# A change to a kernel

A Trainium2 kernel in Tile for eight cores. Each change is traced through the code before it is run; then its result is given, and at the end why.

## The inputs

From the reference program:

~~~python
kernel_name = 'mk_xattn_ffn_d1_seqx_r4_336b1c'
~~~

The reference program's inputs, by name, type and shape, before any split over the cores:

~~~text
x: bfloat16 [8, 256, 256]
ctx_1024: bfloat16 [8, 256, 256]
L0_xattn_W_q: bfloat16 [256, 256]
L0_xattn_W_k: bfloat16 [256, 256]
L0_xattn_W_v: bfloat16 [256, 256]
L0_xattn_b_v: bfloat16 [256]
L0_xattn_W_o: bfloat16 [256, 256]
L0_xattn_b_o: bfloat16 [256]
L0_ffn_wg: bfloat16 [256, 8]
L0_ffn_w1: bfloat16 [8, 256, 1024]
L0_ffn_b1: bfloat16 [8, 1024]
L0_ffn_w2: bfloat16 [8, 1024, 256]
L0_ffn_b2: bfloat16 [8, 256]
~~~

## The kernel

This version passes the check below.

~~~python
import contextlib
import numpy as np
import ml_dtypes
import concourse.bass as bass
from concourse import mybir
BF = mybir.dt.bfloat16
F32 = mybir.dt.float32
ALU = mybir.AluOpType
ACT = mybir.ActivationFunctionType
AX = mybir.AxisListType
R8 = ("core_a", "core_b", "hbm")
NEG = -1.0e30
C_ID, C_N0, C_N1, C_T0, C_T1, C_US, C_ON, C_IO, C_END = 0, 128, 256, 384, 512, 640, 768, 896, 1152
def input_shard_spec():
    return {"x": (R8, None, None), "ctx_1024": (R8, None, None)}
def _tables():
    p = np.arange(128)[:, None]
    f = np.arange(128)[None, :]
    c = np.zeros((128, C_END), np.float32)
    c[:, C_ID:C_ID + 128] = p == f
    strict = np.where(f < p, 0.0, NEG)
    first = strict.copy()
    first[0, 0] = 0.0
    c[:, C_N0:C_N0 + 128] = first
    c[:, C_N1:C_N1 + 128] = strict
    c[:, C_T0:C_T0 + 128] = first.T
    c[:, C_T1:C_T1 + 128] = strict.T
    c[:, C_US:C_US + 128] = p < f
    c[:, C_ON:C_ON + 128] = 1.0
    c[:, C_IO:C_IO + 256] = np.arange(256)[None, :] - 256.0
    rank = np.zeros((8, 128, 16), np.float32)
    for r in range(8):
        rank[r, :, :r] = 1.0
    rank[:, :, 8] = -(p[:, 0] % 32 == 16).astype(np.float32)
    rank[:, :, 9] = 1e-5
    return c.astype(ml_dtypes.bfloat16), rank
def kernel(tc, ins, outs):
    nc = tc.nc
    out = outs[0]
    V, S, G, T = nc.vector, nc.scalar, nc.gpsimd, nc.tensor
    ctab, rtab = _tables()
    ctab = nc.inline_tensor(ctab, "ctab")
    rtab = nc.inline_tensor(rtab, "rtab")
    with contextlib.ExitStack() as es:
        cp = es.enter_context(tc.tile_pool(name="consts", bufs=1))
        wp = es.enter_context(tc.tile_pool(name="weights", bufs=1))
        ap = es.enter_context(tc.tile_pool(name="acts", bufs=1))
        tp = es.enter_context(tc.tile_pool(name="tmp", bufs=2))
        ps = es.enter_context(tc.tile_pool(name="ps", bufs=1, space=bass.MemoryType.PSUM))
        def big(name, shape=(128, 1024), dt=F32):
            return ps.tile(list(shape), dt, tag="w", bufs=3, name=name)
        def one(name, shape=(128, 512), dt=F32):
            return ps.tile(list(shape), dt, tag="q", bufs=2, name=name)
        S.preload_act_table_set("natural_log_exp_and_others")
        zz = cp.tile([128, 512], BF, name="zz")
        wqp = wp.tile([128, 2, 16, 32], BF, name="wqp")
        wkp = wp.tile([128, 2, 16, 32], BF, name="wkp")
        V.memset(zz[:], 0.0)
        G.memset(wkp[:], 0.0)
        V.memset(wqp[:], 0.0)
        warm = big("warm")
        for i in range(8):
            T.matmul(warm[:, 0:512], lhsT=zz[:, 0:128], rhs=zz[:], start=True, stop=True)
        x_sb = ap.tile([128, 2, 256], BF, name="x_sb")
        c_sb = ap.tile([128, 2, 256], BF, name="c_sb")
        ct = cp.tile([128, C_END], BF, name="ct")
        wraw = {n: wp.tile([128, 2, 256], BF, name="w" + n) for n in "qkvo"}
        ld = lambda n: ins["L0_xattn_W_" + n][:, :].rearrange("(k p) f -> p k f", p=128)
        rt = cp.tile([128, 16], F32, name="rt")
        brow = cp.tile([1, 2, 256], BF, name="brow")
        nc.sync.dma_start(out=x_sb[:], in_=ins["x"][0].rearrange("(a p) d -> p a d", p=128))
        nc.scalar.dma_start(out=c_sb[:], in_=ins["ctx_1024"][0].rearrange("(a p) d -> p a d", p=128))
        nc.sync.dma_start(out=ct[:], in_=ctab[:, :])
        nc.scalar.dma_start(out=wraw["k"][:], in_=ld("k"))
        nc.sync.dma_start(out=wraw["q"][:], in_=ld("q"))
        pid = nc.sync.partition_id()
        nc.sync.dma_start(out=rt[:], in_=rtab[bass.ds(pid, 1), :, :].rearrange("o p r -> (o p) r"))
        nc.sync.dma_start(out=wraw["v"][:], in_=ld("v"))
        nc.sync.dma_start(out=brow[:, 0, :], in_=ins["L0_xattn_b_v"][:].unsqueeze(0))
        nc.sync.dma_start(out=brow[:, 1, :], in_=ins["L0_xattn_b_o"][:].unsqueeze(0))
        nc.sync.dma_start(out=wraw["o"][:], in_=ld("o"))
        wg = wp.tile([128, 2, 8], BF, name="wg")
        nc.sync.dma_start(out=wg[:], in_=ins["L0_ffn_wg"][:, :].rearrange("(k p) e -> p k e", p=128))
        b1raw = cp.tile([64, 128], BF, name="b1raw")
        nc.sync.dma_start(out=b1raw[:], in_=ins["L0_ffn_b1"][:, :].rearrange("e (t p) -> (e t) p", p=128))
        b2sb = cp.tile([8, 256], BF, name="b2sb")
        nc.sync.dma_start(out=b2sb[:], in_=ins["L0_ffn_b2"][:, :])
        w1, w2 = [], []
        for e in range(8):
            a = wp.tile([128, 2, 1024], BF, name=f"w1_{e}")
            b = wp.tile([128, 8, 256], BF, name=f"w2_{e}")
            nc.sync.dma_start(out=a[:], in_=ins["L0_ffn_w1"][e].rearrange("(k p) h -> p k h", p=128))
            nc.sync.dma_start(out=b[:], in_=ins["L0_ffn_w2"][e].rearrange("(k p) h -> p k h", p=128))
            w1.append(a)
            w2.append(b)
        ident = ct[:, C_ID:C_ID + 128]
        ones = ct[:, C_ON:C_ON + 128]
        ustrict = ct[:, C_US:C_US + 128]
        krow, eps = rt[:, 8:9], rt[:, 9:10]
        def mask4(c):
            return ct[:, c:c + 128].unsqueeze(1).to_broadcast([128, 4, 128])
        S.copy(out=wkp[:, :, :, 0:16], in_=wraw["k"][:].rearrange("p k (h c) -> p k h c", c=16))
        G.tensor_scalar(out=wqp[:, :, :, 0:16], in0=wraw["q"][:].rearrange("p k (h c) -> p k h c", c=16), scalar1=0.25, scalar2=None, op0=ALU.mult)
        mpad = ap.tile([128, 2, 16, 32], BF, name="mpad")
        G.memset(mpad[:], 0.0)
        va = ap.tile([128, 2, 16, 17], BF, name="va")
        G.memset(va[:, :, :, 16:17], 1.0)
        mskp = ap.tile([128, 2, 2, 8], BF, name="mskp")
        G.memset(mskp[:], 0.0)
        def ln_tile(src, dst, t, nm, eng):
            st = tp.tile([128, 6], F32, name=f"st{nm}{t}", tag="st")
            mv = tp.tile([128, 2], F32, name=f"mv{nm}{t}", tag="mv")
            rs = tp.tile([128, 1], F32, name=f"rs{nm}{t}", tag="rs")
            V.bn_stats(out=st[:], in_=src[:, t, :])
            V.bn_aggr(out=mv[:], in_=st[:])
            S.activation(out=rs[:], in_=mv[:, 1:2], func=ACT.Ln, bias=eps)
            S.activation(out=rs[:], in_=rs[:], func=ACT.Exp, scale=-0.5)
            eng.tensor_scalar(out=dst[:, t, :], in0=src[:, t, :], scalar1=mv[:, 0:1], scalar2=rs[:], op0=ALU.subtract, op1=ALU.mult)
        def transp_t(src, dst, t, eng, nm):
            w = big(f"tp{nm}{t}", (128, 2, 128), BF)
            for k in range(2):
                T.transpose(w[:, k, :], src[:, t, k * 128:(k + 1) * 128], ident)
            eng(dst[:, :, t * 128:(t + 1) * 128], w[:])
        vcopy = lambda o, i: V.tensor_copy(out=o, in_=i)
        scopy = lambda o, i: S.copy(out=o, in_=i)
        cT = ap.tile([128, 2, 256], BF, name="cT")
        xT = ap.tile([128, 2, 256], BF, name="xT")
        xn = ap.tile([128, 2, 256], BF, name="xn")
        for t in range(2):
            transp_t(c_sb, cT, t, scopy, "c")
        for t in range(2):
            ln_tile(x_sb, xn, t, "1", V)
        kps = big("kps")
        kb = ap.tile([128, 4, 256], BF, name="kb")
        for q in range(4):
            for k in range(2):
                T.matmul(kps[:, q * 256:(q + 1) * 256], lhsT=wkp[:, k, 4 * q:4 * q + 4, :].rearrange("p h c -> p (h c)"), rhs=cT[:, k, :], start=(k == 0), stop=(k == 1))
        for hf in range(2):
            S.activation(out=kb[:, 2 * hf:2 * hf + 2, :].rearrange("p q t -> p (q t)"), in_=kps[:, hf * 512:(hf + 1) * 512], func=ACT.Identity, bias=krow)
        for t in range(2):
            transp_t(xn, xT, t, vcopy, "x")
        qps = [one(f"qps{i}", (128, 2, 256)) for i in range(2)]
        qb = ap.tile([128, 4, 256], BF, name="qb")
        for q in range(4):
            for k in range(2):
                T.matmul(qps[q // 2][:, q % 2, :], lhsT=wqp[:, k, 4 * q:4 * q + 4, :].rearrange("p h c -> p (h c)"), rhs=xT[:, k, :], start=(k == 0 and q % 2 == 0), stop=(k == 1), skip_group_check=True)
        for i in range(2):
            V.tensor_copy(out=qb[:, 2 * i:2 * i + 2, :], in_=qps[i][:])
        vps = big("vps")
        for t in range(2):
            o = vps[:, t * 256:(t + 1) * 256]
            T.matmul(o, lhsT=ones[0:1, :], rhs=brow[:, 0, :], start=True, stop=False)
            for k in range(2):
                T.matmul(o, lhsT=cT[:, k, t * 128:(t + 1) * 128], rhs=wraw["v"][:, k, :], start=False, stop=(k == 1))
        S.copy(out=va[:, :, :, 0:16], in_=vps[:, 0:512].rearrange("p (t h c) -> p t h c", t=2, c=16))
        def scores(nm, lhs, rhs, lt, rt_, jp, mask):
            sp = big(nm)
            for q in range(4):
                for j2 in range(2):
                    j = 2 * jp + j2
                    o = j2 * 512 + q * 128
                    T.matmul(sp[:, o:o + 128], lhsT=lhs[32 * j:32 * j + 32, q, lt * 128:(lt + 1) * 128], rhs=rhs[32 * j:32 * j + 32, q, rt_ * 128:(rt_ + 1) * 128], start=(q == 0 or mask is None), stop=(mask is None), skip_group_check=True)
            if mask is not None:
                for j2 in range(2):
                    T.matmul(sp[:, j2 * 512:(j2 + 1) * 512], lhsT=ident, rhs=mask4(mask), start=False, stop=True, skip_group_check=True)
            return sp
        mx4 = mpad[:].rearrange("p t (q j) c -> p t j q c", j=4)
        mtmp = ap.tile([128, 2, 2, 2, 4], F32, name="mtmp")
        qb2 = ap.tile([128, 4, 256], BF, name="qb2")
        pT = ap.tile([128, 3, 16, 128], BF, name="pT")
        def rmax(dst, sp):
            V.tensor_reduce(out=dst, in_=sp[:].rearrange("p (j q i) -> p j q i", j=2, q=4), axis=AX.X, op=ALU.max)
        def addmax(t, jp, eng):
            P = slice(64 * jp, 64 * jp + 64)
            for q in range(4):
                T.matmul(qps[q // 2][P, q % 2, t * 128:(t + 1) * 128], lhsT=mpad[:, t, 4 * q + 2 * jp:4 * q + 2 * jp + 2, :].rearrange("p h c -> p (h c)"), rhs=ident, start=False, stop=True, skip_group_check=True)
            for i in range(2):
                eng(qb2[P, 2 * i:2 * i + 2, t * 128:(t + 1) * 128], qps[i][P, :, t * 128:(t + 1) * 128])
        def expo(sp, blk, jp):
            S.activation(out=pT[:, blk].rearrange("p (q j) i -> p j q i", j=4)[:, 2 * jp:2 * jp + 2], in_=sp[:].rearrange("p (j q i) -> p j q i", j=2, q=4), func=ACT.Exp)
        def smax1(jp):
            for jt in range(2):
                rmax(mtmp[:, jp, jt], scores(f"s1_{jp}{jt}", qb, kb, 1, jt, jp, C_N1 if jt else None))
            V.tensor_tensor(out=mx4[:, 1, 2 * jp:2 * jp + 2, :, 16], in0=mtmp[:, jp, 0], in1=mtmp[:, jp, 1], op=ALU.max)
        def smax0(jp):
            rmax(mx4[:, 0, 2 * jp:2 * jp + 2, :, 16], scores(f"s0_{jp}", qb, kb, 0, 0, jp, C_N0))
        def sexp1(jp):
            expo(scores(f"t1_{jp}", kb, qb2, 0, 1, jp, None), 1, jp)
            expo(scores(f"t2_{jp}", kb, qb2, 1, 1, jp, C_T1), 2, jp)
        def sexp0(jp):
            expo(scores(f"t0_{jp}", kb, qb2, 0, 0, jp, C_T0), 0, jp)
        smax1(0)
        addmax(1, 0, scopy)
        smax1(1)
        sexp1(0)
        addmax(1, 1, scopy)
        smax0(0)
        sexp1(1)
        addmax(0, 0, scopy)
        smax0(1)
        sexp0(0)
        addmax(0, 1, vcopy)
        sexp0(1)
        b1T = cp.tile([128, 64], F32, name="b1T")
        acc = ap.tile([128, 2, 256], F32, name="acc")
        x2 = ap.tile([128, 2, 256], BF, name="x2")
        x2T = ap.tile([128, 2, 256], BF, name="x2T")
        at = ap.tile([128, 2, 256], BF, name="at")
        aT = ap.tile([128, 2, 256], BF, name="aT")
        rden = ap.tile([128, 2, 16], F32, name="rden")
        lg = ap.tile([128, 2, 8], F32, name="lg")
        mx = ap.tile([128, 2, 8], F32, name="mx")
        for t in (1, 0):
            avp = one(f"avp{t}")
            for j in range(4):
                for q in range(4):
                    h = 4 * q + j
                    o = avp[:, h * 17:h * 17 + 17]
                    if t == 0:
                        T.matmul(o, lhsT=pT[:, 0, h, :], rhs=va[:, 0, h, :], start=True, stop=True)
                    else:
                        T.matmul(o, lhsT=pT[:, 1, h, :], rhs=va[:, 0, h, :], start=True, stop=False)
                        T.matmul(o, lhsT=pT[:, 2, h, :], rhs=va[:, 1, h, :], start=False, stop=True)
            av4 = avp[:, 0:272].rearrange("p (h c) -> p h c", c=17)
            V.reciprocal(out=rden[:, t, :], in_=av4[:, :, 16])
            V.tensor_tensor(out=at[:, t].rearrange("p (h c) -> p h c", c=16), in0=av4[:, :, 0:16], in1=rden[:, t, :].unsqueeze(2).to_broadcast([128, 16, 16]), op=ALU.mult)
            transp_t(at, aT, t, scopy, "a")
            op_ = one(f"op{t}", (128, 256))
            T.matmul(op_[:], lhsT=ones[0:1, :], rhs=brow[:, 1, :], start=True, stop=False)
            for k in range(2):
                T.matmul(op_[:], lhsT=aT[:, k, t * 128:(t + 1) * 128], rhs=wraw["o"][:, k, :], start=False, stop=(k == 1))
            V.tensor_tensor(out=acc[:, t], in0=op_[:], in1=x_sb[:, t], op=ALU.add)
            ln_tile(acc, x2, t, "2", V)
            transp_t(x2, x2T, t, vcopy, "y")
            lps = one(f"lps{t}", (128, 8))
            for k in range(2):
                T.matmul(lps[:], lhsT=x2T[:, k, t * 128:(t + 1) * 128], rhs=wg[:, k, :], start=(k == 0), stop=(k == 1))
            V.tensor_copy(out=lg[:, t], in_=lps[:])
            V.max(out=mx[:, t, :], in_=lg[:, t, :])
        bp = big("bp", (128, 64), BF)
        T.transpose(bp[:], b1raw[:], ident[0:64, 0:64])
        S.copy(out=b1T[:], in_=bp[:])
        m12 = ap.tile([128, 2, 8], BF, name="m12")
        msk = ap.tile([128, 2, 2, 8], BF, name="msk")
        V.tensor_tensor(out=m12[:], in0=lg[:], in1=mx[:, :, 1:2].to_broadcast([128, 2, 8]), op=ALU.is_ge)
        cps = big("cps")
        T.matmul(cps[:, 0:16], lhsT=ustrict, rhs=m12[:].rearrange("p t e -> p (t e)"), start=True, stop=False)
        G.tensor_copy(out=mskp[:, 0, 1, :], in_=m12[:, 0, :])
        T.matmul(cps[:, 0:16], lhsT=ones, rhs=mskp[:, 0].rearrange("p t e -> p (t e)"), start=False, stop=True)
        lsel = ap.tile([128, 2, 8], F32, name="lsel")
        V.scalar_tensor_tensor(out=lsel[:], in0=m12[:], scalar=-256.0, in1=cps[:, 0:16].rearrange("p (t e) -> p t e", t=2), op0=ALU.mult, op1=ALU.add)
        pe_ = ap.tile([128, 2, 8, 128], BF, name="pe_")
        for e in range(8):
            for t in range(2):
                V.tensor_scalar(out=pe_[:, t, e, :], in0=ct[:, C_IO:C_IO + 128], scalar1=lsel[:, t, e:e + 1], scalar2=None, op0=ALU.is_equal)
        xd = ap.tile([128, 8, 2, 128], BF, name="xd")
        for eg in range(2):
            dps = big(f"dps{eg}")
            for m in range(2):
                for t in range(2):
                    T.matmul(dps[:, m * 512:(m + 1) * 512], lhsT=x2[:, t, m * 128:(m + 1) * 128], rhs=pe_[:, t, 4 * eg:4 * eg + 4, :].rearrange("p e s -> p (e s)"), start=(t == 0), stop=(t == 1))
            (scopy if eg else vcopy)(xd[:, 4 * eg:4 * eg + 4].rearrange("p e m s -> p m e s"), dps[:].rearrange("p (m e s) -> p m e s", m=2, e=4))
        V.tensor_tensor(out=msk[:, 0], in0=lg[:], in1=mx[:, :, 0:1].to_broadcast([128, 2, 8]), op=ALU.is_ge)
        V.tensor_tensor(out=msk[:, 1], in0=m12[:], in1=msk[:, 0], op=ALU.subtract)
        G.tensor_copy(out=mskp[:, :, 1, :], in_=msk[:, :, 0, :])
        df = ap.tile([128, 2], F32, name="df")
        V.tensor_tensor(out=df[:], in0=mx[:, :, 1], in1=mx[:, :, 0], op=ALU.subtract)
        rr = ap.tile([128, 2, 2], F32, name="rr")
        S.activation(out=rr[:, 1, :], in_=df[:], func=ACT.Exp)
        g1 = ap.tile([128, 2, 2], F32, name="g1")
        V.tensor_scalar(out=rr[:, 0, :], in0=rr[:, 1, :], scalar1=1.0, scalar2=None, op0=ALU.add)
        V.reciprocal(out=g1[:, 0, :], in_=rr[:, 0, :])
        V.tensor_tensor(out=g1[:, 1, :], in0=g1[:, 0, :], in1=rr[:, 1, :], op=ALU.mult)
        cps2 = one("cps2")
        for t in range(2):
            T.matmul(cps2[:, 0:16], lhsT=ones, rhs=msk[:, :, t, :], start=(t == 0), stop=(t == 1))
        cnt = ap.tile([128, 16], F32, name="cnt")
        V.tensor_copy(out=cnt[:], in_=cps2[:, 0:16])
        call = ap.tile([128, 8, 16], F32, name="call")
        with tc.collective(replica_groups=[list(range(8))], shared_outs=[call[:]], sems=1) as cc:
            (recv,) = cc.sems
            inc = cc.remote_dma_broadcast_einops(call[:], cnt[:], remote_sem=recv, repeat="R p f -> S p R f")
            cc.wait_inc(recv, inc, acquire=[call[:]])
        cps3 = one("cps3")
        T.matmul(cps3[:, 0:32], lhsT=ustrict, rhs=msk[:].rearrange("p k t e -> p (k t e)"), start=True, stop=False)
        T.matmul(cps3[:, 0:32], lhsT=ones, rhs=mskp[:].rearrange("p k t e -> p (k t e)"), start=False, stop=True)
        lp = ap.tile([128, 2, 2, 8], F32, name="lp")
        V.tensor_copy(out=lp[:], in_=cps3[:, 0:32].rearrange("p (k t e) -> p k t e", k=2, t=2))
        cw = ap.tile([128, 8, 16], F32, name="cw")
        G.tensor_tensor(out=cw[:], in0=call[:], in1=rt[:, 0:8].unsqueeze(2).to_broadcast([128, 8, 16]), op=ALU.mult)
        base = ap.tile([128, 16], F32, name="base")
        V.tensor_reduce(out=base[:], in_=cw[:].rearrange("p r c -> p c r"), axis=AX.X, op=ALU.add)
        tot = ap.tile([128, 8], F32, name="tot")
        V.tensor_reduce(out=tot[:], in_=call[:, :, 0:8].rearrange("p r c -> p c r"), axis=AX.X, op=ALU.add)
        G.tensor_tensor(out=base[:, 8:16], in0=base[:, 8:16], in1=tot[:], op=ALU.add)
        vld = ap.tile([128, 2, 2, 8], F32, name="vld")
        G.tensor_tensor(out=vld[:], in0=lp[:], in1=base[:].rearrange("p (k e) -> p k e", k=2).unsqueeze(2).to_broadcast([128, 2, 2, 8]), op=ALU.add)
        V.scalar_tensor_tensor(out=vld[:], in0=vld[:], scalar=512.0, in1=msk[:], op0=ALU.is_lt, op1=ALU.mult)
        G.tensor_tensor(out=vld[:], in0=vld[:], in1=g1[:].unsqueeze(3).to_broadcast([128, 2, 2, 8]), op=ALU.mult)
        gate = ap.tile([128, 2, 8], BF, name="gate")
        G.tensor_tensor(out=gate[:], in0=vld[:, 0], in1=vld[:, 1], op=ALU.add)
        ptb = ap.tile([128, 2, 8, 128], BF, name="ptb")
        for t in range(2):
            pps = big(f"pps{t}", (128, 8, 128), BF)
            for e in range(8):
                T.transpose(pps[:, e, :], pe_[:, t, e, :], ident)
            vcopy(ptb[:, t], pps[:])
        gps = big("gps", (128, 512))
        for e in range(8):
            for t in range(2):
                T.matmul(gps[:, e:e + 1], lhsT=pe_[:, t, e, :], rhs=gate[:, t, e:e + 1], start=(t == 0), stop=(t == 1))
        gs = ap.tile([128, 8], F32, name="gs")
        V.tensor_copy(out=gs[:], in_=gps[:, 0:8])
        gtp = big("gtp", (8, 2, 128), BF)
        for t in range(2):
            T.transpose(gtp[:, t, :], gate[:, t, :], ident)
        gT = ap.tile([8, 2, 128], BF, name="gT")
        V.tensor_copy(out=gT[:], in_=gtp[:])
        comb = one("comb", (128, 2, 256))
        for t in range(2):
            T.matmul(comb[:, t, :], lhsT=gT[:, t, :], rhs=b2sb[:], start=(t == 0), stop=False, skip_group_check=True)
        for e in range(8):
            hps = big(f"h{e}")
            hT = tp.tile([128, 8, 128], BF, name=f"hT{e}", tag="hT")
            for ht in range(8):
                for k in range(2):
                    T.matmul(hps[:, ht * 128:(ht + 1) * 128], lhsT=w1[e][:, k, ht * 128:(ht + 1) * 128], rhs=xd[:, e, k, :], start=(k == 0), stop=(k == 1))
            for ht in range(8):
                bias = b1T[:, e * 8 + ht:e * 8 + ht + 1]
                o, i = hT[:, ht, :], hps[:, ht * 128:(ht + 1) * 128]
                if ht < 4:
                    S.activation(out=o, in_=i, func=ACT.Relu, bias=bias)
                else:
                    V.tensor_scalar(out=o, in0=i, scalar1=bias, scalar2=0.0, op0=ALU.add, op1=ALU.max)
            yps = one(f"y{e}", (128, 256))
            for ht in range(8):
                T.matmul(yps[:], lhsT=hT[:, ht, :], rhs=w2[e][:, ht, :], start=(ht == 0), stop=(ht == 7))
            ysb = tp.tile([128, 256], BF, name=f"ysb{e}", tag="ysb")
            S.activation(out=ysb[:], in_=yps[:], func=ACT.Copy, scale=gs[:, e:e + 1])
            for t in range(2):
                T.matmul(comb[:, t, :], lhsT=ptb[:, t, e, :], rhs=ysb[:], start=False, stop=(e == 7), skip_group_check=True)
        fin = ap.tile([128, 2, 256], BF, name="fin")
        every = ap.tile([128, 8, 512], BF, name="every")
        V.tensor_tensor(out=fin[:], in0=comb[:], in1=acc[:], op=ALU.add)
        with tc.collective(replica_groups=[list(range(8))], shared_outs=[every[:]], sems=1) as cc:
            (recv,) = cc.sems
            inc = cc.remote_dma_broadcast_einops(every[:], fin[:].rearrange("p t d -> p (t d)"), remote_sem=recv, repeat="R p f -> S p R f")
            cc.wait_inc(recv, inc, acquire=[every[:]])
        for r in range(8):
            (nc.sync if r % 2 else nc.scalar).dma_start(out=out[r].rearrange("(a p) d -> p a d", p=128), in_=every[:, r].rearrange("p (a d) -> p a d", a=2))
~~~

## The check

Each version is built for the chip and then run in the instruction-level simulator with its race detector on. The run must end, and the outputs must be finite and agree with the reference within bounds. A version can fail by a data race, a semaphore race, a deadlock, NaN or inf, wrong values, a read of memory that it has not written, or a refusal by the build. The simulator fills memory that was never written with NaN and refuses most reads of bytes that still belong to an earlier tile. Tile gives a tile its slot at its first write; tiles of one tag take their slots in the order in which the code first writes them, while other ready work may be reordered; a deadlock over slots is found when the kernel is built. The race detector takes semaphore waits and drains, with what follows from them, as order. Queue order serves between TensorE's matmuls and transposes, except in the row-tile case below; on another engine it does not order a compute instruction's write after an earlier compute instruction's read, whatever the distance. It also counts as data races, when nothing orders them, two engines on one PSUM bank and 32-partition quadrant, reads included; two matmuls from different row tiles of one tiling mode into one bank and quadrant; and two Pool instructions in which different Q7 cores both read or both write the same 16 partitions, the cores being counted from each operand's start partition. A wait on an engine's compute instruction covers its earlier compute instructions. Most reads of SBUF or PSUM bytes last written under another tensor's name are refused, padding included.

## Change 1, to the kernel above

~~~diff
--- before.py
+++ after.py
@@ -5,12 +5,15 @@
 from concourse import mybir
 BF = mybir.dt.bfloat16
 F32 = mybir.dt.float32
+I32 = mybir.dt.int32
+U32 = mybir.dt.uint32
+ET = mybir.EngineType
 ALU = mybir.AluOpType
 ACT = mybir.ActivationFunctionType
 AX = mybir.AxisListType
 R8 = ("core_a", "core_b", "hbm")
 NEG = -1.0e30
-C_ID, C_N0, C_N1, C_T0, C_T1, C_US, C_ON, C_IO, C_END = 0, 128, 256, 384, 512, 640, 768, 896, 1152
+C_ID, C_N0, C_N1, C_T0, C_T1, C_US, C_ON, C_IO, C_E8, C_END = 0, 128, 256, 384, 512, 640, 768, 896, 1408, 1416
 def input_shard_spec():
     return {"x": (R8, None, None), "ctx_1024": (R8, None, None)}
 def _tables():
@@ -27,7 +30,8 @@
     c[:, C_T1:C_T1 + 128] = strict.T
     c[:, C_US:C_US + 128] = p < f
     c[:, C_ON:C_ON + 128] = 1.0
-    c[:, C_IO:C_IO + 256] = np.arange(256)[None, :] - 256.0
+    c[:, C_IO:C_IO + 512] = np.arange(512)[None, :] - 256.0
+    c[:, C_E8:C_E8 + 8] = np.arange(8)[None, :]
     rank = np.zeros((8, 128, 16), np.float32)
     for r in range(8):
         rank[r, :, :r] = 1.0
@@ -46,7 +50,8 @@
         wp = es.enter_context(tc.tile_pool(name="weights", bufs=1))
         ap = es.enter_context(tc.tile_pool(name="acts", bufs=1))
         tp = es.enter_context(tc.tile_pool(name="tmp", bufs=2))
-        ps = es.enter_context(tc.tile_pool(name="ps", bufs=1, space=bass.MemoryType.PSUM))
+        ps1 = contextlib.ExitStack()
+        ps = ps1.enter_context(tc.tile_pool(name="ps", bufs=1, space=bass.MemoryType.PSUM))
         def big(name, shape=(128, 1024), dt=F32):
             return ps.tile(list(shape), dt, tag="w", bufs=3, name=name)
         def one(name, shape=(128, 512), dt=F32):
@@ -210,6 +215,7 @@
         rden = ap.tile([128, 2, 16], F32, name="rden")
         lg = ap.tile([128, 2, 8], F32, name="lg")
         mx = ap.tile([128, 2, 8], F32, name="mx")
+        idx = ap.tile([128, 2, 8], U32, name="idx")
         for t in (1, 0):
             avp = one(f"avp{t}")
             for j in range(4):
@@ -237,32 +243,80 @@
                 T.matmul(lps[:], lhsT=x2T[:, k, t * 128:(t + 1) * 128], rhs=wg[:, k, :], start=(k == 0), stop=(k == 1))
             V.tensor_copy(out=lg[:, t], in_=lps[:])
             V.max(out=mx[:, t, :], in_=lg[:, t, :])
+            V.max_index(out=idx[:, t, :], in_max=mx[:, t, :], in_values=lg[:, t, :])
         bp = big("bp", (128, 64), BF)
         T.transpose(bp[:], b1raw[:], ident[0:64, 0:64])
         S.copy(out=b1T[:], in_=bp[:])
+        b2p = one("b2p", (128, 2, 8), BF)
+        for m in range(2):
+            T.transpose(b2p[:, m, :], b2sb[:, m * 128:(m + 1) * 128], ident[0:8, 0:8])
+        b2T = cp.tile([128, 2, 8], F32, name="b2T")
+        V.tensor_copy(out=b2T[:], in_=b2p[:])
+        ps1.close()
+        ps = es.enter_context(tc.tile_pool(name="ps2", bufs=1, space=bass.MemoryType.PSUM))
+        def bank(name, tag, bufs, shape=(128, 2, 256), dt=F32):
+            return ps.tile(list(shape), dt, tag=tag, bufs=bufs, name=name)
+        yy = [bank(f"y{i}", f"y{i}", 1) for i in range(2)]
+        for y in yy:
+            V.memset(y[:], 0.0)
+        e8 = ct[:, C_E8:C_E8 + 8].unsqueeze(1).unsqueeze(1).to_broadcast([128, 2, 2, 8])
+        i4 = idx[:, :, 0:2].rearrange("p t k -> p k t").unsqueeze(3).to_broadcast([128, 2, 2, 8])
+        msk = ap.tile([128, 2, 2, 8], BF, name="msk")
         m12 = ap.tile([128, 2, 8], BF, name="m12")
-        msk = ap.tile([128, 2, 2, 8], BF, name="msk")
-        V.tensor_tensor(out=m12[:], in0=lg[:], in1=mx[:, :, 1:2].to_broadcast([128, 2, 8]), op=ALU.is_ge)
-        cps = big("cps")
-        T.matmul(cps[:, 0:16], lhsT=ustrict, rhs=m12[:].rearrange("p t e -> p (t e)"), start=True, stop=False)
+        cum = ap.tile([128, 2, 2, 8], BF, name="cum")
+        idf = ap.tile([128, 2, 2], F32, name="idf")
+        V.tensor_copy(out=idf[:], in_=idx[:, :, 0:2].rearrange("p t k -> p k t"))
+        i4 = idf[:].unsqueeze(3).to_broadcast([128, 2, 2, 8])
+        V.tensor_tensor(out=msk[:], in0=e8, in1=i4, op=ALU.is_equal)
+        V.tensor_tensor(out=m12[:], in0=msk[:, 0], in1=msk[:, 1], op=ALU.add)
         G.tensor_copy(out=mskp[:, 0, 1, :], in_=m12[:, 0, :])
-        T.matmul(cps[:, 0:16], lhsT=ones, rhs=mskp[:, 0].rearrange("p t e -> p (t e)"), start=False, stop=True)
+        V.tensor_tensor(out=cum[:], in0=e8, in1=i4, op=ALU.is_gt)
+        G.tensor_copy(out=mskp[:, 1, 1, :], in_=msk[:, 1, 0, :])
+        mskq = ap.tile([128, 2, 8], BF, name="mskq")
+        G.memset(mskq[:, 0, :], 0.0)
+        G.tensor_copy(out=mskq[:, 1, :], in_=msk[:, 0, 0, :])
+        ra = bank("ra", "d", 2, (128, 512))
+        cb = bank("cb", "d", 2, (128, 512))
+        for t in range(2):
+            T.matmul(cb[:, 0:8], lhsT=ones, rhs=m12[:, t, :], start=(t == 0), stop=(t == 1))
+        T.matmul(ra[:, 0:16], lhsT=ustrict, rhs=m12[:].rearrange("p t e -> p (t e)"), start=True, stop=False)
+        T.matmul(ra[:, 0:16], lhsT=ones, rhs=mskp[:, 0].rearrange("p t e -> p (t e)"), start=False, stop=True)
+        ni = ap.tile([1, 16], I32, name="ni")
+        V.tensor_scalar(out=ni[:, 0:8], in0=cb[0:1, 0:8], scalar1=1.0, scalar2=None, op0=ALU.max)
         lsel = ap.tile([128, 2, 8], F32, name="lsel")
-        V.scalar_tensor_tensor(out=lsel[:], in0=m12[:], scalar=-256.0, in1=cps[:, 0:16].rearrange("p (t e) -> p t e", t=2), op0=ALU.mult, op1=ALU.add)
-        pe_ = ap.tile([128, 2, 8, 128], BF, name="pe_")
-        for e in range(8):
+        V.scalar_tensor_tensor(out=lsel[:], in0=m12[:], scalar=-256.0, in1=ra[:, 0:16].rearrange("p (t e) -> p t e", t=2), op0=ALU.mult, op1=ALU.add)
+        why = "counts and prefix sums of the 512 local assignments"
+        for eng, et in ((T, ET.PE), (V, ET.DVE), (S, ET.Activation)):
+            _, nv = nc.values_load_multi_w_load_instructions(ni[0:1, 0:8], [et], min_val=1, max_val=256, skip_runtime_bounds_check_because=why)
+            for g in range(2):
+                eng.move_shape([eng.shape_register(4 * g + i) for i in range(4)], [[(1, nv[4 * g + i])] for i in range(4)])
+            if et != ET.PE:
+                for g in range(2):
+                    eng.move_shape([eng.shape_register(8 + 4 * g + i) for i in range(4)], [[(1, nv[4 * g + i]), (256, 2)] for i in range(4)])
+        for k in range(2):
             for t in range(2):
-                V.tensor_scalar(out=pe_[:, t, e, :], in0=ct[:, C_IO:C_IO + 128], scalar1=lsel[:, t, e:e + 1], scalar2=None, op0=ALU.is_equal)
-        xd = ap.tile([128, 8, 2, 128], BF, name="xd")
-        for eg in range(2):
-            dps = big(f"dps{eg}")
-            for m in range(2):
-                for t in range(2):
-                    T.matmul(dps[:, m * 512:(m + 1) * 512], lhsT=x2[:, t, m * 128:(m + 1) * 128], rhs=pe_[:, t, 4 * eg:4 * eg + 4, :].rearrange("p e s -> p (e s)"), start=(t == 0), stop=(t == 1))
-            (scopy if eg else vcopy)(xd[:, 4 * eg:4 * eg + 4].rearrange("p e m s -> p m e s"), dps[:].rearrange("p (m e s) -> p m e s", m=2, e=4))
-        V.tensor_tensor(out=msk[:, 0], in0=lg[:], in1=mx[:, :, 0:1].to_broadcast([128, 2, 8]), op=ALU.is_ge)
-        V.tensor_tensor(out=msk[:, 1], in0=m12[:], in1=msk[:, 0], op=ALU.subtract)
-        G.tensor_copy(out=mskp[:, :, 1, :], in_=msk[:, :, 0, :])
+                T.matmul(cb[:, 8:16], lhsT=ones, rhs=cum[:, k, t, :], start=(k == 0 and t == 0), stop=(k == 1 and t == 1))
+        for t in range(2):
+            T.matmul(cb[:, 16:32], lhsT=ones, rhs=msk[:, :, t, :], start=(t == 0), stop=(t == 1))
+        T.matmul(ra[:, 16:32], lhsT=ustrict, rhs=msk[:, 0].rearrange("p t e -> p (t e)"), start=True, stop=False)
+        T.matmul(ra[:, 16:32], lhsT=ones, rhs=mskq[:].rearrange("p t e -> p (t e)"), start=False, stop=True)
+        T.matmul(ra[:, 32:48], lhsT=ustrict, rhs=msk[:, 1].rearrange("p t e -> p (t e)"), start=True, stop=False)
+        T.matmul(ra[:, 32:48], lhsT=ones, rhs=mskp[:, 1].rearrange("p t e -> p (t e)"), start=False, stop=True)
+        offc = ap.tile([128, 24], F32, name="offc")
+        V.tensor_copy(out=offc[:], in_=cb[:, 8:32])
+        V.tensor_copy(out=ni[:, 8:16], in_=cb[0:1, 8:16])
+        offv = {}
+        for eng, et in ((V, ET.DVE), (S, ET.Activation)):
+            _, offv[et] = nc.values_load_multi_w_load_instructions(ni[0:1, 8:16], [et], min_val=0, max_val=512, skip_runtime_bounds_check_because=why)
+        cnt = ap.tile([128, 16], F32, name="cnt")
+        G.tensor_copy(out=cnt[:], in_=offc[:, 8:24])
+        call = ap.tile([128, 8, 16], F32, name="call")
+        with tc.collective(replica_groups=[list(range(8))], shared_outs=[call[:]], sems=1) as cc:
+            (recv,) = cc.sems
+            inc = cc.remote_dma_broadcast_einops(call[:], cnt[:], remote_sem=recv, repeat="R p f -> S p R f")
+            cc.wait_inc(recv, inc, acquire=[call[:]])
+        lp = ap.tile([128, 2, 2, 8], F32, name="lp")
+        V.tensor_copy(out=lp[:], in_=ra[:, 16:48].rearrange("p (k t e) -> p k t e", k=2, t=2))
         df = ap.tile([128, 2], F32, name="df")
         V.tensor_tensor(out=df[:], in0=mx[:, :, 1], in1=mx[:, :, 0], op=ALU.subtract)
         rr = ap.tile([128, 2, 2], F32, name="rr")
@@ -271,74 +325,101 @@
         V.tensor_scalar(out=rr[:, 0, :], in0=rr[:, 1, :], scalar1=1.0, scalar2=None, op0=ALU.add)
         V.reciprocal(out=g1[:, 0, :], in_=rr[:, 0, :])
         V.tensor_tensor(out=g1[:, 1, :], in0=g1[:, 0, :], in1=rr[:, 1, :], op=ALU.mult)
-        cps2 = one("cps2")
-        for t in range(2):
-            T.matmul(cps2[:, 0:16], lhsT=ones, rhs=msk[:, :, t, :], start=(t == 0), stop=(t == 1))
-        cnt = ap.tile([128, 16], F32, name="cnt")
-        V.tensor_copy(out=cnt[:], in_=cps2[:, 0:16])
-        call = ap.tile([128, 8, 16], F32, name="call")
-        with tc.collective(replica_groups=[list(range(8))], shared_outs=[call[:]], sems=1) as cc:
-            (recv,) = cc.sems
-            inc = cc.remote_dma_broadcast_einops(call[:], cnt[:], remote_sem=recv, repeat="R p f -> S p R f")
-            cc.wait_inc(recv, inc, acquire=[call[:]])
-        cps3 = one("cps3")
-        T.matmul(cps3[:, 0:32], lhsT=ustrict, rhs=msk[:].rearrange("p k t e -> p (k t e)"), start=True, stop=False)
-        T.matmul(cps3[:, 0:32], lhsT=ones, rhs=mskp[:].rearrange("p k t e -> p (k t e)"), start=False, stop=True)
-        lp = ap.tile([128, 2, 2, 8], F32, name="lp")
-        V.tensor_copy(out=lp[:], in_=cps3[:, 0:32].rearrange("p (k t e) -> p k t e", k=2, t=2))
+        prod = ap.tile([128, 2, 2, 2, 8], F32, name="prod")
+        ro = ap.tile([128, 2, 8], F32, name="ro")
+        G.tensor_tensor(out=ro[:], in0=lsel[:], in1=offc[:, 0:8].unsqueeze(1).to_broadcast([128, 2, 8]), op=ALU.add)
+        G.tensor_tensor(out=prod[:, 0], in0=msk[:], in1=ro[:].unsqueeze(1).to_broadcast([128, 2, 2, 8]), op=ALU.mult)
+        slot = ap.tile([128, 2, 2, 2], F32, name="slot")
+        V.tensor_reduce(out=slot[:, 0], in_=prod[:, 0], axis=AX.X, op=ALU.add)
         cw = ap.tile([128, 8, 16], F32, name="cw")
         G.tensor_tensor(out=cw[:], in0=call[:], in1=rt[:, 0:8].unsqueeze(2).to_broadcast([128, 8, 16]), op=ALU.mult)
-        base = ap.tile([128, 16], F32, name="base")
-        V.tensor_reduce(out=base[:], in_=cw[:].rearrange("p r c -> p c r"), axis=AX.X, op=ALU.add)
-        tot = ap.tile([128, 8], F32, name="tot")
-        V.tensor_reduce(out=tot[:], in_=call[:, :, 0:8].rearrange("p r c -> p c r"), axis=AX.X, op=ALU.add)
-        G.tensor_tensor(out=base[:, 8:16], in0=base[:, 8:16], in1=tot[:], op=ALU.add)
-        vld = ap.tile([128, 2, 2, 8], F32, name="vld")
-        G.tensor_tensor(out=vld[:], in0=lp[:], in1=base[:].rearrange("p (k e) -> p k e", k=2).unsqueeze(2).to_broadcast([128, 2, 2, 8]), op=ALU.add)
-        V.scalar_tensor_tensor(out=vld[:], in0=vld[:], scalar=512.0, in1=msk[:], op0=ALU.is_lt, op1=ALU.mult)
-        G.tensor_tensor(out=vld[:], in0=vld[:], in1=g1[:].unsqueeze(3).to_broadcast([128, 2, 2, 8]), op=ALU.mult)
-        gate = ap.tile([128, 2, 8], BF, name="gate")
-        G.tensor_tensor(out=gate[:], in0=vld[:, 0], in1=vld[:, 1], op=ALU.add)
-        ptb = ap.tile([128, 2, 8, 128], BF, name="ptb")
-        for t in range(2):
-            pps = big(f"pps{t}", (128, 8, 128), BF)
+        G.tensor_tensor(out=cw[:, :, 8:16], in0=cw[:, :, 8:16], in1=call[:, :, 0:8], op=ALU.add)
+        for w in (4, 2, 1):
+            G.tensor_tensor(out=cw[:, 0:w], in0=cw[:, 0:w], in1=cw[:, w:2 * w], op=ALU.add)
+        G.tensor_tensor(out=prod[:, 1], in0=lp[:], in1=cw[:, 0].rearrange("p (k e) -> p k e", k=2).unsqueeze(2).to_broadcast([128, 2, 2, 8]), op=ALU.add)
+        G.tensor_tensor(out=prod[:, 1], in0=prod[:, 1], in1=msk[:], op=ALU.mult)
+        for w in (4, 2, 1):
+            G.tensor_tensor(out=prod[:, 1, :, :, 0:w], in0=prod[:, 1, :, :, 0:w], in1=prod[:, 1, :, :, w:2 * w], op=ALU.add)
+        gk = ap.tile([128, 2, 2], F32, name="gk")
+        G.tensor_scalar(out=gk[:], in0=prod[:, 1, :, :, 0], scalar1=512.0, scalar2=None, op0=ALU.is_lt)
+        G.tensor_tensor(out=gk[:], in0=gk[:], in1=g1[:], op=ALU.mult)
+        gm = ap.tile([128, 2, 2, 512], BF, name="gm")
+        for t in range(2):
+            for k in range(2):
+                G.tensor_scalar(out=gm[:, t, k, :], in0=ct[:, C_IO:C_IO + 512], scalar1=slot[:, 0, k, t:t + 1], scalar2=gk[:, k, t:t + 1], op0=ALU.is_equal, op1=ALU.mult)
+        pe_ = ap.tile([128, 2, 8, 256], BF, name="pe_")
+        xd = ap.tile([128, 8, 2, 256], BF, name="xd")
+        yT = ap.tile([128, 2, 768], BF, name="yT")
+        hT = ap.tile([128, 2, 8, 256], BF, name="hT")
+        r1 = lambda eng, a, e: a.shape_from_register(eng.shape_register(e))
+        r2 = lambda eng, a, e: a.shape_from_register(eng.shape_register(8 + e))
+        def onehot(e):
+            for t in range(2):
+                V.tensor_scalar(out=pe_[:, t, e, :], in0=ct[:, C_IO:C_IO + 256], scalar1=lsel[:, t, e:e + 1], scalar2=None, op0=ALU.is_equal)
+        def dispatch(e):
+            d = bank(f"d{e}", "d", 2)
+            for m in range(2):
+                for t in range(2):
+                    T.matmul(r1(T, d[:, m], e), lhsT=x2[:, t, m * 128:(m + 1) * 128], rhs=r1(T, pe_[:, t, e], e), start=(t == 0), stop=(t == 1), skip_group_check=True)
+            if e % 2:
+                S.activation(out=r2(S, xd[:, e], e), in_=r2(S, d[:], e), func=ACT.Copy)
+            else:
+                V.tensor_copy(out=r2(V, xd[:, e], e), in_=r2(V, d[:], e))
+        def layer1(e):
+            for hp in range(4):
+                h = bank(f"h{e}_{hp}", "h", 4)
+                for j in range(2):
+                    ht = 2 * hp + j
+                    for k in range(2):
+                        T.matmul(r1(T, h[:, j], e), lhsT=w1[e][:, k, ht * 128:(ht + 1) * 128], rhs=r1(T, xd[:, e, k], e), start=(k == 0), stop=(k == 1), skip_group_check=True)
+                for j in range(2):
+                    ht = 2 * hp + j
+                    bias = b1T[:, e * 8 + ht:e * 8 + ht + 1]
+                    if j:
+                        S.activation(out=r1(S, hT[:, e % 2, ht], e), in_=r1(S, h[:, j], e), func=ACT.Relu, bias=bias)
+                    else:
+                        V.tensor_scalar(out=r1(V, hT[:, e % 2, ht], e), in0=r1(V, h[:, j], e), scalar1=bias, scalar2=0.0, op0=ALU.add, op1=ALU.max)
+        def layer2(e):
+            y = yy[e % 2]
+            for m in range(2):
+                for ht in range(8):
+                    T.matmul(r1(T, y[:, m], e), lhsT=w2[e][:, ht, m * 128:(m + 1) * 128], rhs=r1(T, hT[:, e % 2, ht], e), start=(ht == 0), stop=(ht == 7), skip_group_check=True)
+            S.activation(out=yT[:, 0, bass.ds(offv[ET.Activation][e], 256)], in_=y[:, 0], func=ACT.Identity, bias=b2T[:, 0, e:e + 1])
+            V.tensor_scalar(out=yT[:, 1, bass.ds(offv[ET.DVE][e], 256)], in0=y[:, 1], scalar1=b2T[:, 1, e:e + 1], scalar2=None, op0=ALU.add)
+        gT = ap.tile([128, 4, 256], BF, name="gT")
+        def ffn():
+            for e in range(3):
+                onehot(e)
+            dispatch(0)
+            dispatch(1)
+            layer1(0)
             for e in range(8):
-                T.transpose(pps[:, e, :], pe_[:, t, e, :], ident)
-            vcopy(ptb[:, t], pps[:])
-        gps = big("gps", (128, 512))
-        for e in range(8):
+                if e + 3 < 8:
+                    onehot(e + 3)
+                if e + 2 < 8:
+                    dispatch(e + 2)
+                if e + 1 < 8:
+                    layer1(e + 1)
+                layer2(e)
+        with tc.manual_schedule(engines={ET.PE, ET.DVE, ET.Activation}):
+            ffn()
+        for t in range(2):
+            V.tensor_tensor(out=gm[:, t, 0], in0=gm[:, t, 0], in1=gm[:, t, 1], op=ALU.add)
+        gp = bank("gp", "d", 2, (128, 4, 256), BF)
+        for t in range(2):
+            for st in range(4):
+                T.transpose(gp[:, st, t * 128:(t + 1) * 128], gm[:, t, 0, st * 128:(st + 1) * 128], ident)
+        V.tensor_copy(out=gT[:], in_=gp[:])
+        comb = bank("comb", "d", 2)
+        ysl = ap.tile([128, 4, 256], BF, name="ysl")
+        for st in range(4):
+            yp = bank(f"yp{st}", "h", 4, (128, 256), BF)
+            for m in range(2):
+                T.transpose(yp[:, m * 128:(m + 1) * 128], yT[:, m, st * 128:(st + 1) * 128], ident)
+            (scopy if st % 2 else vcopy)(ysl[:, st], yp[:])
+        for st in range(4):
             for t in range(2):
-                T.matmul(gps[:, e:e + 1], lhsT=pe_[:, t, e, :], rhs=gate[:, t, e:e + 1], start=(t == 0), stop=(t == 1))
-        gs = ap.tile([128, 8], F32, name="gs")
-        V.tensor_copy(out=gs[:], in_=gps[:, 0:8])
-        gtp = big("gtp", (8, 2, 128), BF)
-        for t in range(2):
-            T.transpose(gtp[:, t, :], gate[:, t, :], ident)
-        gT = ap.tile([8, 2, 128], BF, name="gT")
-        V.tensor_copy(out=gT[:], in_=gtp[:])
-        comb = one("comb", (128, 2, 256))
-        for t in range(2):
-            T.matmul(comb[:, t, :], lhsT=gT[:, t, :], rhs=b2sb[:], start=(t == 0), stop=False, skip_group_check=True)
-        for e in range(8):
-            hps = big(f"h{e}")
-            hT = tp.tile([128, 8, 128], BF, name=f"hT{e}", tag="hT")
-            for ht in range(8):
-                for k in range(2):
-                    T.matmul(hps[:, ht * 128:(ht + 1) * 128], lhsT=w1[e][:, k, ht * 128:(ht + 1) * 128], rhs=xd[:, e, k, :], start=(k == 0), stop=(k == 1))
-            for ht in range(8):
-                bias = b1T[:, e * 8 + ht:e * 8 + ht + 1]
-                o, i = hT[:, ht, :], hps[:, ht * 128:(ht + 1) * 128]
-                if ht < 4:
-                    S.activation(out=o, in_=i, func=ACT.Relu, bias=bias)
-                else:
-                    V.tensor_scalar(out=o, in0=i, scalar1=bias, scalar2=0.0, op0=ALU.add, op1=ALU.max)
-            yps = one(f"y{e}", (128, 256))
-            for ht in range(8):
-                T.matmul(yps[:], lhsT=hT[:, ht, :], rhs=w2[e][:, ht, :], start=(ht == 0), stop=(ht == 7))
-            ysb = tp.tile([128, 256], BF, name=f"ysb{e}", tag="ysb")
-            S.activation(out=ysb[:], in_=yps[:], func=ACT.Copy, scale=gs[:, e:e + 1])
-            for t in range(2):
-                T.matmul(comb[:, t, :], lhsT=ptb[:, t, e, :], rhs=ysb[:], start=False, stop=(e == 7), skip_group_check=True)
+                T.matmul(comb[:, t, :], lhsT=gT[:, st, t * 128:(t + 1) * 128], rhs=ysl[:, st], start=(st == 0 and t == 0), stop=(st == 3), skip_group_check=True)
         fin = ap.tile([128, 2, 256], BF, name="fin")
         every = ap.tile([128, 8, 512], BF, name="every")
         V.tensor_tensor(out=fin[:], in0=comb[:], in1=acc[:], op=ALU.add)
~~~

### Trace

1. The diff, hunk by hunk.
- Constants: I32, U32, ET; the iota grows to 512 columns at 896..1407, `C_E8` takes 1408..1415, `C_END` = 1416.
- PSUM: pool `ps` moves to its own stack `ps1`, closed before pool `ps2` opens.
- Routing: `idx` from `V.max_index`; `b2T` from two transposes; `msk`, `m12`, `cum` from indices.
- Counts: `ra`, `cb` (tag "d"), `ni`, register loads, `move_shape`, `offc`, `cnt` and the collective moved up.
- Gates: Pool chain `ro`, `prod`, `cw`, `gk`, `gm`; V reduce to `slot`.
- FFN: register-sized matmuls and evacuations, `yT` written at register offsets, a manual schedule.
- Combine: `gm` added over k, transposed to `gT`, `yT` transposed to `ysl`, eight matmuls into `comb`.

2. PSUM space. The old pool holds 3 x 4 KiB (w) plus 2 x 2 KiB (q) = 16 KiB. `ps2` holds y0 and y1 (2 banks), d (2), h (4) = 8 banks = 16 KiB. Both fill PSUM, so `ps2` fits only because `ps1.close()` comes first. Every old tile's last reader (`b1T`, `b2T`, `lg`) is written above the close. No later line names `big` or `one`. SBUF shrinks in `ptb` and grows in `pe_`, `xd`, `hT`, `gm`; the expert weights `w1` and `w2` take 64 KiB and the rest stays far below about 208 KiB.

3. Constants in bf16. Iota is -256..255, all exact integers in 8 significant bits. `e8` is 0..7. `_tables` fills both regions, so every column of `ct` is loaded.

4. Index masks. `idx` row (t, 0:2) gives the top two; `idf` converts to F32. `msk[k,t,e] = (e == idx)`, m12 is their sum, at most 1 where the indices differ. The first `i4` on raw `idx` is overwritten and unused. A token contributes at most once per expert, so counts are at most 256, agreeing with `max_val=256`.

5. Counts and prefixes. `cb[:, 0:8]` sums m12 over both t. `cum` is 1 where e > idx, so `cb[:, 8:16]` is the number of assignments to lower experts, 0..512. For `ra[:,0:16]`, ustrict gives the rank within a tile and `mskp[:,0]` adds tile 0's total to tile 1 only. For `ra[:,16:32]`, `mskq` has zeros for t=0 and `msk[:,0,0]` for t=1. For `ra[:,32:48]`, `mskp[:,1]` was memset and gets `msk[:,1,0]`. All bytes are written.
Does a second start=True in `ra` or `cb` spoil an earlier group? The Trainium skill's PSUM page says that it clears the bits of the bank, not data. Each earlier group has its stop before the next start in TensorE order, so nothing later accumulates into it.

6. V reads `cb[0:1, 0:8]` while TensorE later writes `cb[:, 8:16]` in one bank. The tracker serializes same-bank pairs of two engines within a tensor, so the pair is ordered. The same covers S and V reading `h[:,1]` and `h[:,0]`, and `y[:,0]` and `y[:,1]`: they share a bank and lose overlap only.

7. Registers. `ni[:,0:8]` = max(count, 1), so an empty expert has n = 1. TensorE gets 8 one-dimensional shapes; V and S get 8 more of (1,n),(256,2). Both `xd[:, e]` and `d[:]` have rows 256 elements apart, which fits step 256. The number of shape registers and how the builder tracks their writes are not in the printed lines.

8. FFN first trip. onehot(0..2); `lsel = rank - 256` for chosen tokens matches one column of -256..-1; unchosen rows have values >= 0 and match none. dispatch(0) writes n columns for each m; V copies exactly n x 2 into `xd`. layer1(0) reads n columns of `xd`, writes n of `h[:, j]`, and V or S writes n of `hT[:, 0, ht]`. layer2(0) reads those n. Is any unwritten byte read? All three engines load the same `ni`, so the extents agree. Only the y evacuation reads all 256 columns, and `V.memset(y[:], 0.0)` wrote both whole banks first; later columns hold zeros or an older expert's finite values.

9. Middle trip e=3: onehot(6), dispatch(5), layer1(4) into `hT[:,0]`, layer2(3) from `hT[:,1]` into y1. The previous reader of `hT[:,0]` is layer2(2) and the previous readers of y1 are layer2(1)'s evacuations; both come earlier in trace order and are tracked dependencies. Last trip e=7: only layer2(7). The queue orders agree: each evacuation on V and S stands where its TensorE producer stands, so a slot wait on "h" (4 tiles per expert) always looks to an earlier entry.

10. Tag "d" order: `cb` is written first, then `ra`, d0..d7, `gp`, `comb`. With two slots, d0 needs `cb` freed: its readers are `ni` and `offc`. d1 needs `ra` freed: `lsel` and `lp`. All are V reads printed before the block and need no Pool result. `slot` on V waits on Pool's `prod[:,0]`, which needs `msk`, `lsel` and `offc` only. `cw` waits for the collective, fed by `cnt` from `offc`. No cycle appears.

11. `yT` coverage. Expert e writes [off_e, off_e+256). Since off_{e+1} - off_e <= 256, writes leave no gap, and later experts overwrite the garbage tail in the same engine's order. An empty expert writes at the offset its successor overwrites. off_7 + 256 >= 512, so columns 0..511 are all written; the largest end is 512 + 256 = 768, the width. V and S own different m, so they never overlap.

12. Gates. `slot` = off + rank - 256, -256..255, matched by the 512-wide iota. `cw` weighted by rank, plus all first-choice counts in 8:16, folded 4, 2, 1, equals the old `base`. Then (lp + base)·msk folds over eight experts and is compared with 512, as before. Pool touches no PSUM here: `offc` and `lp` are SBUF copies. Every Pool operand starts at partition 0, so core shares match.

13. Combine. The two k slices of `gm` mark different slots, so adding them is exact. `gp` and `yp` are even-width bf16 transposes, fully written where read. `comb` starts only at st=0,t=0; the t=1 columns find cleared bits and overwrite. b2 enters before the gate through `b2T`, giving gate·(y+b2), as in the old sum.

14. Weighing. Arithmetic, extents, slots and banks close. The riskiest new access is the 256-column y read and offset write; the memset and the offsets' spacing close it. What remains is how the builder handles shape registers and register pressure. The forecast is a pass.

Verdict before the run: it passes the check (chance of passing: 75 in 100).

### Result

The version passed the check.

## Why change 1 passed

A near version read memory that it had not written, or went out of bounds:

~~~text
concourse.bass_interp.WorkerFailure: Worker process crashed during simulation: 4 (exit code 1), 5 (exit code 1), 7 (exit code 1), 8 (exit code 1)
Worker 4 raised RuntimeError: Attempt to read data for psum tensor y0_854 (id: 47) accessed memory that's potentially conflicting with
- t0_0_395 (line 56, id: 20)
- tpy1_487 (line 56, id: 25)
~~~

From that version to this one:

~~~diff
--- before.py
+++ after.py
@@ -257,4 +257,7 @@
         def bank(name, tag, bufs, shape=(128, 2, 256), dt=F32):
             return ps.tile(list(shape), dt, tag=tag, bufs=bufs, name=name)
+        yy = [bank(f"y{i}", f"y{i}", 1) for i in range(2)]
+        for y in yy:
+            V.memset(y[:], 0.0)
         e8 = ct[:, C_E8:C_E8 + 8].unsqueeze(1).unsqueeze(1).to_broadcast([128, 2, 2, 8])
         i4 = idx[:, :, 0:2].rearrange("p t k -> p k t").unsqueeze(3).to_broadcast([128, 2, 2, 8])
@@ -273,6 +276,6 @@
         G.memset(mskq[:, 0, :], 0.0)
         G.tensor_copy(out=mskq[:, 1, :], in_=msk[:, 0, 0, :])
-        ra = bank("ra", "y", 2, (128, 512))
-        cb = bank("cb", "y", 2, (128, 512))
+        ra = bank("ra", "d", 2, (128, 512))
+        cb = bank("cb", "d", 2, (128, 512))
         for t in range(2):
             T.matmul(cb[:, 0:8], lhsT=ones, rhs=m12[:, t, :], start=(t == 0), stop=(t == 1))
@@ -378,5 +381,5 @@
                         V.tensor_scalar(out=r1(V, hT[:, e % 2, ht], e), in0=r1(V, h[:, j], e), scalar1=bias, scalar2=0.0, op0=ALU.add, op1=ALU.max)
         def layer2(e):
-            y = bank(f"y{e}", "y", 2)
+            y = yy[e % 2]
             for m in range(2):
                 for ht in range(8):
@@ -408,5 +411,5 @@
                 T.transpose(gp[:, st, t * 128:(t + 1) * 128], gm[:, t, 0, st * 128:(st + 1) * 128], ident)
         V.tensor_copy(out=gT[:], in_=gp[:])
-        comb = bank("comb", "y", 2)
+        comb = bank("comb", "d", 2)
         ysl = ap.tile([128, 4, 256], BF, name="ysl")
         for st in range(4):
~~~

The place most likely to break is `layer2`'s evacuation. TensorE writes only the expert's run-time count of columns through `r1(T, y[:, m], e)`. The readers `in_=y[:, 0]` and `in0=y[:, 1]` take all 256 columns of each half.

In the near version `y = bank(f"y{e}", "y", 2)` made a fresh tile per expert and nothing wrote its remaining columns. The message shows the refused read: `y0_854` accessed bytes still belonging to `t0_0_395` and `tpy1_487`, tiles of the earlier pool `ps` (`scores` and `transp_t`). The rule comes from the message and the stated check: most reads of bytes last written under another tensor's name are refused, this one among them.

Here `yy` holds two tiles for the whole block, and `V.memset(y[:], 0.0)` writes each whole 2 KiB bank under its own name before any matmul into it. `y = yy[e % 2]` reuses those names, so columns past the count hold zeros or an older expert's finite values. Those values land in `yT` past the expert's own slots. The next expert's write at its larger or equal offset covers them, and columns from 512 on are never read. Moving `ra`, `cb` and `comb` to tag "d" leaves the y banks to these two tiles.

On a chip. No chip run of this version is shown, and a pass in the simulator leaves that open.

The trace in hindsight. The forecast was right. Step 8 decided it: it asked whether the 256-column y read meets unwritten bytes and closed that with the memset; step 11 closed the garbage tail through the offsets. Step 5 says "Each earlier group has its stop before the next start in TensorE order", which holds in the printed order. Step 10 has a false clause: the reads of `ra` do need Pool results, since its matmuls behind `lsel` and `lp` take `mskp` and `mskq`, which Pool writes; those Pool copies need only `m12` and `msk`, so its conclusion that no cycle appears stands. Step 7 left shape-register tracking open, and step 9 rested on tracked dependencies of register-sized operands; the pass settles both for the build and the simulator only.

To carry over. When a matmul's width becomes a run-time count while its reader keeps a fixed width, check that every column read was written under that same tile's name, and that the surplus columns are overwritten or never used downstream.
